# A change to a kernel

A Trainium2 kernel in Tile for eight cores. Each change is traced through the code before it is run; then its result is given, and at the end why.

## The inputs

From the reference program:

~~~python
kernel_name = 'mk_macaron_d1_jaxref_r8_a2d548'
~~~

The reference program's inputs, by name, type and shape, before any split over the cores:

~~~text
L0_attn_x: bfloat16 [16, 256, 128]
L0_attn_ln_w: bfloat16 [128]
L0_attn_ln_b: bfloat16 [128]
L0_attn_wq: bfloat16 [16, 128, 8]
L0_attn_wk: bfloat16 [16, 128, 8]
L0_attn_wv: bfloat16 [16, 128, 8]
L0_attn_wo: bfloat16 [128, 128]
L0_ffn_ln1_weight: bfloat16 [128]
L0_ffn_ln1_bias: bfloat16 [128]
L0_ffn_ln2_weight: bfloat16 [128]
L0_ffn_ln2_bias: bfloat16 [128]
L0_ffn_qkv_weight: bfloat16 [256, 128]
L0_ffn_proj_weight: bfloat16 [128, 128]
L0_ffn_router_weight: bfloat16 [128, 8]
L0_ffn_moe_w1: bfloat16 [8, 128, 512]
L0_ffn_moe_w2: bfloat16 [8, 512, 128]
~~~

## The kernel

This version passes the check below. Lines that stand in the diff are not repeated here, as marked.

~~~python
import numpy as np
import ml_dtypes
from contextlib import ExitStack
from concourse import bass, mybir
BF = mybir.dt.bfloat16
F32 = mybir.dt.float32
I32 = mybir.dt.int32
ALU = mybir.AluOpType
ACTF = mybir.ActivationFunctionType
AX = mybir.AxisListType
ET = mybir.EngineType
GROUPS = [list(range(8))]
EPS = 1e-5
NEG = -1.0e9
ISQ8 = 1.0 / (8.0 ** 0.5)
CAP = 1280.0
LO, HI = 1.0e-15, 1.0e15
LNEXP = "natural_log_exp_and_others"
def input_shard_spec():
    return {"L0_attn_x": (None, ("core_a", "core_b", "hbm"), None)}
class K:
    pass
def bc(ap, axis, n):
    u = ap.unsqueeze(axis)
    shape = list(u.shape)
    shape[axis] = n
    return u.broadcast_to(shape)
def const_table():
    p = np.arange(128)
    f = np.arange(128)
    cols = {}
    cols["ident"] = (f[None] == p[:, None])
    cols["kmask"] = ((f[None] >> 4) == ((p[:, None] >> 3) & 7))
    cols["vmask"] = ((f[None, :64] >> 3) == (p[:, None] >> 4))
    cols["cneg"] = np.where(f[None, :16] < (p[:, None] & 15), NEG, 0.0)
    cols["rmask"] = (f[None, :4] == (p[:, None] >> 5))
    i, r4, b8 = p >> 5, (p >> 3) & 3, p & 7
    t = 32 * r4 + 4 * b8 + i
    cols["tri"] = (t[:, None] <= t[None, :])
    cols["lt"] = ((f[None] >> 3) == (p[:, None] >> 3)) & (f[None] > p[:, None])
    cols["ssum"] = (f[None, :16] == (p[:, None] >> 3))
    cols["ga"] = ((f[None] >> 3) > (p[:, None] & 15))
    cols["gb"] = ((f[None] >> 3) == (p[:, None] & 15))
    cols["ones"] = np.ones((128, 1))
    cols["cm"] = (f[None, :8] > (p[:, None] >> 4))
    off, o = {}, 0
    for n, a in cols.items():
        off[n] = (o, o + a.shape[1])
        o += a.shape[1]
    return np.concatenate([np.asarray(a, np.float32) for a in cols.values()], 1).astype(ml_dtypes.bfloat16), off
def setup(k):
    nc, cp, ins = k.nc, k.const, k.ins
    tab, off = const_table()
    dram = nc.inline_tensor(tab, name="ctab")
    xt = k.work.tile([128, 4, 128], BF, name="xt")
    qk = cp.tile([128, 2, 128], BF, name="qkraw")
    ct = cp.tile([128, tab.shape[1]], BF, name="ctab_sb")
    lnb = cp.tile([128, 6], BF, name="lnb")
    pw = cp.tile([128, 128], BF, name="pwraw")
    k.wr = cp.tile([128, 8], BF, name="wr")
    k.w1 = cp.tile([128, 8, 512], BF, name="w1")
    k.w2 = cp.tile([128, 8, 4, 128], BF, name="w2")
    names = ["L0_ffn_ln1_weight", "L0_ffn_ln1_bias", "L0_ffn_ln2_weight", "L0_ffn_ln2_bias", "L0_attn_ln_w", "L0_attn_ln_b"]
    def lnload(q, j):
        q.dma_start(out=lnb[:, j : j + 1], in_=ins[names[j]].rearrange("(p o) -> p o", o=1))
    def wload(e):
        nc.sync.dma_start(out=k.w1[:, e : e + 2, :], in_=ins["L0_ffn_moe_w1"][e : e + 2].rearrange("e h f -> h e f"))
        nc.sync.dma_start(out=k.w2[:, e : e + 2, :, :], in_=ins["L0_ffn_moe_w2"][e : e + 2].rearrange("e (t p) h -> p e t h", p=128))
    nc.sync.dma_start(out=xt[:].rearrange("p a b -> p (a b)"), in_=ins["L0_attn_x"].rearrange("s (b i) h -> (s b) (i h)", i=4))
    nc.scalar.dma_start(out=ct[:], in_=dram[:, :])
    for n, (a, b) in off.items():
        setattr(k, n, ct[:, a:b])
    nc.sync.dma_start(out=qk[:], in_=ins["L0_ffn_qkv_weight"].rearrange("(a p) h -> p a h", p=128))
    lnload(nc.sync, 0)
    lnload(nc.sync, 1)
    nc.sync.dma_start(out=pw[:], in_=ins["L0_ffn_proj_weight"][:, :])
    wload(0)
    lnload(nc.sync, 2)
    lnload(nc.sync, 3)
    nc.sync.dma_start(out=k.wr[:], in_=ins["L0_ffn_router_weight"][:, :])
    for e in (2, 4, 6):
        wload(e)
    k.awo = cp.tile([128, 128], BF, name="awo")
    nc.sync.dma_start(out=k.awo[:], in_=ins["L0_attn_wo"][:, :])
    lnload(nc.sync, 4)
    lnload(nc.sync, 5)
    k.aw = []
    for n in ["L0_attn_wq", "L0_attn_wk", "L0_attn_wv"]:
        t = cp.tile([128, 16, 8], BF, name=n + "_s")
        nc.sync.dma_start(out=t[:], in_=ins[n].rearrange("h p e -> p h e"))
        k.aw.append(t[:].rearrange("p h e -> p (h e)"))
    k.wqm = cp.tile([128, 4, 128], BF, name="wqm")
    nc.gpsimd.memset(k.wqm[:], 0.0)
    for hh in range(4):
        o = k.wqm[:, hh, :].rearrange("p (g x e) -> p g x e", x=4, e=8)[:, :, hh, :]
        nc.gpsimd.tensor_copy(o, k.aw[0].rearrange("p (g x e) -> p g x e", x=4, e=8)[:, :, hh, :])
    k.wsrc = cp.tile([128, 512], BF, name="wsrc")
# ... lines 98 to 103 stand in the diff
    nc.scalar.preload_act_table_set(LNEXP)
    k.lnv = cp.tile([128, 6], F32, name="lnv")
    nc.gpsimd.tensor_copy(k.lnv[:, 0:2], lnb[:, 0:2])
    k.wqkv = cp.tile([128, 4, 64], BF, name="wqkv")
    def early():
        for a in range(2):
            pt = k.bank(6 + a, [128, 128], BF, "wt")
            nc.tensor.transpose(pt[:], qk[:, a, :], k.ident)
            nc.vector.tensor_copy(
                k.wqkv[:, :, 32 * a : 32 * a + 32].rearrange("p x (v d) -> p v x d", v=4),
                pt[:].rearrange("p (v x d) -> p v x d", v=4, x=4),
            )
    def late():
        nc.gpsimd.tensor_copy(k.lnv[:, 2:6], lnb[:, 2:6])
        k.wp = cp.tile([128, 2, 128], BF, name="wp")
        pwp = cp.tile([128, 2, 64], BF, name="pwperm")
        nc.gpsimd.tensor_copy(pwp[:].rearrange("p j (v d) -> p j v d", v=8), pw[:].rearrange("p (v j d) -> p j v d", v=8, j=2))
        pt = k.bank(6, [128, 2, 128], BF, "wt")
        for j in range(2):
            for p in range(2):
                nc.tensor.transpose(pt[64 * p : 64 * p + 64, j, :], pwp[:, j, :], k.ident)
        nc.scalar.copy(k.wp[:], pt[:])
        cmf = cp.tile([128, 1], F32, name="cmf")
        nc.gpsimd.tensor_copy(cmf[:], k.cm[:, bass.ds(k.pid, 1)])
        k.cmf = cmf
    def late2():
        k.gmat = cp.tile([128, 128], BF, name="gmat")
        nc.vector.scalar_tensor_tensor(k.gmat[:], k.gb, k.cmf[:], k.ga, ALU.mult, ALU.add)
    k.early, k.late, k.late2 = early, late, late2
    return xt
def warm(k, bank, n, cols=512, src=None):
    if k.safe:
        return
    t = k.bank(bank, [128, 512], F32, "warm")
    for _ in range(n):
        k.nc.tensor.matmul(t[:, 0:cols], k.wsrc[:, 0:128], (k.wsrc if src is None else src)[:, 0:cols], start=True, stop=True)
def affine_evac(k, dst, src, col, on_act):
    w, b = k.lnv[:, col : col + 1], k.lnv[:, col + 1 : col + 2]
    if on_act:
# ... lines 143 to 149 stand in the diff
    st = k.small.tile([128, 4, 6], F32, name=name + "st", tag="st")
# ... lines 151 to 156 stand in the diff
        V.tensor_scalar(n[:, i, :], src[i], mv[:, i, 0:1], rr[:, i : i + 1], ALU.subtract, ALU.mult)
    def norm(q):
# ... lines 159 to 166 stand in the diff
    for q in range(2):
        for p in range(2):
# ... lines 169 to 180 stand in the diff
    k.nc.scalar.activation(r0[:], mv[:, :, 1], ACTF.Ln, bias=k.eps[:, 0:1], scale=1.0)
    k.nc.scalar.activation(r0[:], r0[:], ACTF.Exp, scale=-0.5)
    return r0
def neg_row_max(k, kx, qt):
    nc, wk = k.nc, k.work
    nm = wk.tile([128, 2, 2, 128], BF, name="nm", tag="nm")
    for p in range(2):
        sS = k.bank(4 + p, [128, 2, 128], F32, "sS")
        nc.tensor.matmul(sS[:], k.cmS, bc(k.ident, 1, 2), start=True, stop=False)
        for b in range(8):
            nc.tensor.matmul(
                sS[32 * (b % 4) : 32 * (b % 4) + 32, b // 4, :],
                qt[64 * p : 64 * p + 64, b].rearrange("h j s -> h (j s)"),
                kx[64 * p : 64 * p + 64, b].rearrange("h a t -> h (a t)"),
                start=False, stop=(b >= 4), tile_position=(64 * p, 32 * (b % 4)),
            )
        mx = k.small.tile([128, 2, 8], F32, name="mx", tag="mx")
        nc.vector.tensor_reduce(mx[:], sS[:].rearrange("h g (a t) -> h g a t", a=8), AX.X, ALU.max)
# ... lines 199 to 219 stand in the diff
        pt = k.bank(q, [128, 2, 128], BF, "pt")
        for p in range(2):
            T.transpose(pt[:, p, :], n[:, 2 * q + p, :], k.ident)
        lt = wk.tile([128, 2, 8, 16], BF, name="ltr", tag="ltr%d" % q)
        affine_evac(k, lt[:], pt[:].rearrange("h p (s b) -> h p b s", b=8), 0, q == 0)
        lts.append(lt)
        warm(k, 6, 2, 256)
    kvs, qts = [], []
    for q in range(2):
        kvX = k.bank(2 + q, [128, 2, 128], F32, "kvX")
        qY = k.bank(4 + q, [128, 2, 128], F32, "qY")
        for x in range(2):
            for p in range(2):
                T.matmul(kvX[64 * p : 64 * p + 64, x, :], k.wqkv[:, 2 + x, :], lts[q][:, p].rearrange("h b s -> h (b s)"), start=True, stop=True)
        for x in range(2):
            for p in range(2):
                T.matmul(qY[64 * p : 64 * p + 64, x, :], k.wqkv[:, x, :], lts[q][:, p].rearrange("h b s -> h (b s)"), start=True, stop=True)
        kv = wk.tile([128, 2, 8, 16], BF, name="kv", tag="kv%d" % q)
        V.tensor_copy(kv[:].rearrange("h x b t -> h x (b t)"), kvX[:])
        qt = wk.tile([128, 8, 2, 16], BF, name="qt", tag="qt%d" % q)
        A.activation(qt[:].rearrange("h b j s -> h j b s"), qY[:].rearrange("h j (b s) -> h j b s", s=16), ACTF.Copy, scale=ISQ8)
        kvs.append(kv)
        qts.append(qt)
# ... lines 243 to 249 stand in the diff
    km = bc(k.kmask.rearrange("h (a t) -> h a t", t=16), 1, 8)
    cm = bc(bc(k.cneg, 1, 2), 1, 8)
    pTs, vxts = [], []
    for q in range(2):
        kx = wk.tile([128, 8, 8, 16], BF, name="kx", tag="kx%d" % q)
        V.tensor_tensor(kx[:], bc(kvs[q][:, 0], 2, 8), km, ALU.mult)
        pT = wk.tile([128, 2, 8, 32], BF, name="pT", tag="pT%d" % q)
        if k.safe:
            nm = neg_row_max(k, kx, qts[q])
        for p in range(2):
            sT = k.bank((6 + p) if q == 0 else p, [128, 8, 32], F32, "sT")
            T.matmul(sT[:], k.ident, cm, start=True, stop=False)
            for b in range(8):
                T.matmul(
                    sT[:, b, :],
                    kx[64 * p : 64 * p + 64, b].rearrange("h a t -> h (a t)"),
                    qts[q][64 * p : 64 * p + 64, b].rearrange("h j s -> h (j s)"),
                    start=False, stop=(b == 7 and not k.safe),
                )
            if k.safe:
                for g in range(2):
                    T.matmul(sT[:, 4 * g : 4 * g + 4, :], nm[:, p, g, :], k.ident, start=False, stop=(g == 1))
            A.activation(pT[:, p], sT[:], ACTF.Exp)
        pTs.append(pT)
    for q in range(2):
        vxt = wk.tile([128, 8, 8, 16], BF, name="vxt", tag="vxt%d" % q)
        V.tensor_tensor(vxt[:], bc(kvs[q][:, 1], 2, 8), km, ALU.mult)
        vxts.append(vxt)
    psls, psos, rls, ots = [], [], [], []
    vxs = []
    psvs = []
    for q in range(2):
        psv = k.bank(2 + q, [128, 8, 128], BF, "psv")
        for b in range(8):
            T.transpose(psv[:, b, :], vxts[q][:, b].rearrange("h a t -> h (a t)"), k.ident)
        psl = k.bank(5 if q == 0 else 7, [128, 8, 32], F32, "psl")
        for p in range(2):
            T.matmul(psl[64 * p : 64 * p + 64], k.vmask, pTs[q][:, p], start=True, stop=True)
        rl = wk.tile([128, 8, 32], F32, name="rl", tag="rl%d" % q)
        A.activation(rl[:], psl[:], ACTF.Ln)
        A.activation(rl[:], rl[:], ACTF.Exp, scale=-1.0)
        vx = wk.tile([128, 8, 128], BF, name="vx", tag="vx%d" % q)
        V.tensor_copy(vx[:], psv[:])
        rls.append(rl)
        vxs.append(vx)
    psps = [None] * 4
    def hres(i):
        psps[i] = k.bank(i, [128, 128], F32, "psp")
        T.matmul(psps[i][:], k.ident, h[:, i, :], start=True, stop=False)
    hres(0)
    hres(1)
    for q in range(2):
        pso = k.bank(4 if q == 0 else 6, [128, 8, 32], F32, "pso")
        for p in range(2):
            for b in range(8):
                T.matmul(pso[64 * p : 64 * p + 64, b, :], vxs[q][:, b, 64 * p : 64 * p + 64], pTs[q][:, p, b, :], start=True, stop=True)
# ... lines 306 to 313 stand in the diff
        for p in range(2):
            i = 2 * q + p
            for j in range(2):
                T.matmul(
                    psps[i][:],
                    ots[q][64 * p : 64 * p + 64, 16 * j : 16 * j + 16, :].rearrange("h s b -> h (s b)"),
# ... lines 320 to 372 stand in the diff
    sel = k.small.tile([128, 4, 8], BF, name="sel", tag="sel")
# ... lines 374 to 397 stand in the diff
    V.tensor_scalar(w2h[:], th[:], -0.25, 0.25, ALU.mult, ALU.add)
    V.tensor_scalar(th[:], th[:], 0.5, None, ALU.mult)
    wa = k.small.tile([128, 4, 8], F32, name="wa", tag="wa")
    V.tensor_tensor(wa[:], lg[:], m8[:, :, 0:1].broadcast_to([128, 4, 8]), ALU.is_ge)
    V.tensor_tensor(wa[:], wa[:], bc(th[:], 2, 8), ALU.mult)
    wb = k.small.tile([128, 4, 8], F32, name="wb", tag="wb")
    V.tensor_tensor(wb[:], sel[:], bc(w2h[:], 2, 8), ALU.mult)
    V.tensor_tensor(wa[:], wa[:], wb[:], ALU.add)
    pre = k.small.tile([128, 5, 8], BF, name="pre", tag="pre")
    V.memset(pre[:, 0, :], 0.0)
# ... lines 408 to 456 stand in the diff
        pt = k.bank(a, [128, 2, 128], BF, "pta")
        for i2 in range(2):
            T.transpose(pt[:, i2, :], n[:, 2 * a + i2, :], k.ident)
        lt = wk.tile([128, 4, 2, 32], BF, name="lta", tag="ltr%d" % a)
        affine_evac(k, lt[:].rearrange("h x i c -> h i x c"), pt[:].rearrange("h i (x c) -> h i x c", c=32), 4, a == 0)
        lts.append(lt[:].rearrange("h x i c -> h x (i c)"))
    r0 = rstd0(k, mv)
    if not k.safe:
        warm(k, 6, 2, 256)
    pk = k.bank(4, [128, 2, 2, 2, 64], F32, "pk")
    pv = k.bank(0, [128, 4, 128], F32, "pv")
    qxs, kTs, vas, kms = [], [], [], []
    for s in range(2):
        for a in range(2):
            T.matmul(pk[:, s, :, a, :], k.aw[1], lts[a][:, 2 * s : 2 * s + 2, :], start=True, stop=True)
        pq = [k.bank(2 - s, [128, 2, 2, 2, 64], F32, "pq"), k.bank(3, [128, 2, 2, 2, 64], F32, "pq")]
        for hh in range(4):
            for a in range(2):
                T.matmul(pq[hh // 2][:, hh % 2, :, a, :], k.wqm[:, hh, :], lts[a][:, 2 * s : 2 * s + 2, :], start=True, stop=True)
        kT = wk.tile([128, 256], BF, name="kT", tag="kT%d" % s)
        qx = wk.tile([128, 2, 512], BF, name="qx", tag="qx%d" % s)
        f1 = lambda ap: ap.rearrange("h s t a c -> h (s t a c)")
        A.copy(kT[:], pk[:, s].rearrange("h t a c -> h (t a c)"))
        if s == 0:
            V.tensor_scalar(qx[:, 0, :], f1(pq[0][:]), ISQ8, None, ALU.mult)
            A.activation(qx[:, 1, :], f1(pq[1][:]), ACTF.Copy, scale=ISQ8)
        else:
            for x in range(2):
                V.tensor_scalar(qx[:, x, :], f1(pq[x][:]), ISQ8, None, ALU.mult)
        for t in (2 * s, 2 * s + 1):
            for a in range(2):
                T.matmul(pv[64 * a : 64 * a + 64, t, :], lts[a][:, t, :], k.aw[2], start=True, stop=True)
        va = wk.tile([128, 2, 16, 9], BF, name="va", tag="va%d" % s)
        G.memset(va[:, :, :, 8:9], 1.0)
        A.copy(va[:, :, :, 0:8], pv[:, 2 * s : 2 * s + 2].rearrange("p t (h d) -> p t h d", d=8))
        km = wk.tile([128, 4, 256], BF, name="kmr", tag="kmr%d" % s)
        kTs.append(kT)
        qxs.append(qx[:].rearrange("h x c -> h (x c)").rearrange("h (n c) -> h n c", n=4))
        vas.append(va)
        kms.append(km)
    def kmask(u):
        s, r = u // 4, u % 4
        if r:
            V.tensor_scalar(kms[s][:, r, :], kTs[s][:], k.rmask[:, r : r + 1], None, ALU.mult)
    kmask(1)
    kmask(2)
# ... lines 503 to 510 stand in the diff
    ons = [wk.tile([128, 2, 16, 8], BF, name="on", tag="on%d" % s) for s in range(2)]
    es = {}
    if k.safe:
        mxa = wk.tile([128, 4, 16], F32, name="mxa", tag="mxa")
        for s in range(2):
            for r in range(4):
                ro = slice(32 * r, 32 * r + 32)
                for t in range(2):
                    nk = 128 * (t + 1)
                    pM = k.bank(5 if (r + t) % 2 == 0 else 0, [128, 4, 256], F32, "pM")
                    for hh in range(4):
                        T.matmul(pM[:, hh, 0:nk], qxs[s][ro, hh, 128 * t : 128 * t + 128], kTs[s][ro, 0:nk], start=(hh % 2 == 0), stop=False, tile_position=(32 * r, 0))
                        T.matmul(pM[:, hh, nk - 128 : nk], k.trm[:], k.ident, start=False, stop=(hh % 2 == 1))
                    V.tensor_reduce(mxa[:, 2 * s + t, 4 * r : 4 * r + 4], pM[:, :, 0:nk], AX.X, ALU.max)
        nma = wk.tile([128, 4, 16], BF, name="nma", tag="nma")
        V.tensor_scalar(nma[:], mxa[:], -1.0, None, ALU.mult)
    def shift(u, pS):
        s, r = u // 4, u % 4
        for hh in range(4):
            T.matmul(pS[:, 256 * hh : 256 * hh + 128], k.ident, k.trm[:], start=False, stop=False)
            for t in range(2):
                neg = nma[:, 2 * s + t, 4 * r + hh : 4 * r + hh + 1].broadcast_to([128, 128])
                T.matmul(pS[:, 256 * hh + 128 * t : 256 * hh + 128 * t + 128], neg, k.ident, start=False, stop=(t == 1 and hh % 2 == 1))
        for hh in range(4):
            neg = nma[:, 2 * s + 1, 4 * r + hh : 4 * r + hh + 1].broadcast_to([128, 128])
            T.matmul(pS[:, 1024 + 128 * hh : 1152 + 128 * hh], k.ident, k.trm[:], start=False, stop=False)
            T.matmul(pS[:, 1024 + 128 * hh : 1152 + 128 * hh], neg, k.ident, start=False, stop=(hh == 3))
    def scores(u):
        s, r = u // 4, u % 4
        qx = qxs[s]
        pS = k.bank(5 if u % 2 == 0 else 0, [128, 1536], F32, "pS")
        if r == 0:
            lhs, rhs, tp = kTs[s][0:32, :], qx[0:32], dict(tile_position=(0, 0))
        else:
            lhs, rhs, tp = kms[s][:, r, :], qx, {}
        for h2 in range(2):
            T.matmul(pS[:, 512 * h2 : 512 * h2 + 512].rearrange("p (h c) -> p h c", h=2), lhs[:, 0:128], rhs[:, 2 * h2 : 2 * h2 + 2, :], start=True, stop=not k.safe, **tp)
        T.matmul(pS[:, 1024:1536].rearrange("p (h c) -> p h c", h=4), lhs[:, 128:256], rhs[:, :, 128:256], start=True, stop=not k.safe, **tp)
        if k.safe:
            shift(u, pS)
        ex = k.expp.tile([128, 1536], BF, name="ex", tag="ex")
        if u == 7:
            A.activation(ex[:, 0:1024], pS[:, 0:1024], ACTF.Exp)
            A.activation(ex[:, 1024:1536], pS[:, 1024:1536], ACTF.Exp)
        else:
            A.activation(ex[:], pS[:], ACTF.Exp)
        eA = ex[:, 0:1024].rearrange("p (h c) -> p h c", h=4)
        eB = ex[:, 1024:1536].rearrange("p (h c) -> p h c", h=4)
        es[u] = (eA, eB)
    def masks(u):
        eA, eB = es[u]
        V.tensor_tensor(eA[:, :, 0:128], eA[:, :, 0:128], tri, ALU.mult)
        V.tensor_tensor(eB, eB, tri, ALU.mult)
    def pvmm(u):
        s, r = u // 4, u % 4
        eA, eB = es[u]
        po, va = pos[s], vas[s]
        for hh in range(4):
            hd = 4 * r + hh
            T.matmul(po[:, 0, hd, :], eA[:, hh, 0:128], va[:, 0, hd, :], start=True, stop=True)
        for hh in range(4):
            hd = 4 * r + hh
            T.matmul(po[:, 1, hd, :], eA[:, hh, 128:256], va[:, 0, hd, :], start=True, stop=False)
            T.matmul(po[:, 1, hd, :], eB[:, hh, :], va[:, 1, hd, :], start=False, stop=True)
    def normalise(s, h0, h1):
        po = pos[s]
# ... lines 577 to 583 stand in the diff
        for t in range(2):
            T.transpose(pt2[:, t, :], ons[s][:, t].rearrange("p h d -> p (h d)"), k.ident)
        V.tensor_copy(ot[:, :, s, :, :].rearrange("p i t c -> p t i c"), pt2[:].rearrange("p t (i c) -> p t i c", i=4))
    scores(0)
    scores(1)
    for u in range(8):
        if u < 6:
            scores(u + 2)
        masks(u)
        if u < 3:
            kmask(u + 5)
        pvmm(u)
        if u == 4:
            normalise(0, 0, 16)
        if u == 5:
# ... lines 599 to 611 stand in the diff
        inc = cc.remote_dma_broadcast_einops(dst, src, remote_sem=recv, rearrange=pattern, sizes={"b": 8})
        cc.wait_inc(recv, inc, acquire=[dst])
# ... lines 614 to 634 stand in the diff
    k.nc, k.tc, k.ins = nc, tc, ins
    out = outs[0]
    with ExitStack() as es:
# ... lines 638 to 644 stand in the diff
        def bank(b, shape, dt, name):
            k.nb += 1
            return k.psum.tile(shape, dt, name="%s_%d" % (name, k.nb), offset=2048 * b)
        k.bank = bank
        k.pid = nc.gpsimd.partition_id()
        k.safe = False
        with tc.manual_schedule(engines={ET.PE, ET.Activation, ET.DVE}):
            xt = setup(k)
            layers(k, xt, out, (k.early, k.late, k.late2))
        rerun = nc.values_load(k.flag[0:1, 0:1], min_val=0, max_val=1)
        with tc.If(rerun > 0):
            k.safe = True
            k.cmS = k.const.tile([128, 8, 16], BF, name="cmS")
            nc.vector.tensor_copy(k.cmS[:], bc(k.cneg, 1, 8))
            k.cmS = k.cmS[:].rearrange("p a s -> p (a s)")
            k.trm = k.const.tile([128, 128], BF, name="trm")
            nc.vector.tensor_scalar(k.trm[:], k.tri, -NEG, NEG, ALU.mult, ALU.add)
            layers(k, xt, out, (None, None, None))
~~~

## The check

Each version is built for the chip and then run in the instruction-level simulator with its race detector on. The run must end, and the outputs must be finite and agree with the reference within bounds. A version can fail by a data race, a semaphore race, a deadlock, NaN or inf, wrong values, a read of memory that it has not written, or a refusal by the build. The simulator fills memory that was never written with NaN and refuses most reads of bytes that still belong to an earlier tile. Tile gives a tile its slot at its first write; tiles of one tag take their slots in the order in which the code first writes them, while other ready work may be reordered; a deadlock over slots is found when the kernel is built. The race detector takes semaphore waits and drains, with what follows from them, as order. Queue order serves between TensorE's matmuls and transposes, except in the row-tile case below; on another engine it does not order a compute instruction's write after an earlier compute instruction's read, whatever the distance. It also counts as data races, when nothing orders them, two engines on one PSUM bank and 32-partition quadrant, reads included; two matmuls from different row tiles of one tiling mode into one bank and quadrant; and two Pool instructions in which different Q7 cores both read or both write the same 16 partitions, the cores being counted from each operand's start partition. A wait on an engine's compute instruction covers its earlier compute instructions. Most reads of SBUF or PSUM bytes last written under another tensor's name are refused, padding included.

## Change 1, to the kernel above

~~~diff
--- before.py
+++ after.py
@@ -98,6 +98,8 @@
     nc.vector.memset(k.wsrc[:], 0.0)
     warm(k, 4, 8)
     k.bad = []
+    k.mhalf = cp.tile([128, 2], F32, name="mhalf")
+    nc.gpsimd.memset(k.mhalf[:], -0.5)
     k.eps = cp.tile([128, 2], F32, name="epsc")
     nc.vector.memset(k.eps[:, 0:1], EPS)
     nc.vector.memset(k.eps[:, 1:2], EPS * EPS)
@@ -143,7 +145,7 @@
         k.nc.scalar.activation(dst, src, ACTF.Identity, bias=b, scale=w)
     else:
         k.nc.vector.tensor_scalar(dst, src, w, b, ALU.mult, ALU.add)
-def layernorm(k, src, mv, n, fused, name, split, mid=None):
+def layernorm(k, src, mv, n, fused, name, split, mid=None, after=None):
     nc = k.nc
     V, A = nc.vector, nc.scalar
     j = 1 if fused else 0
@@ -151,6 +153,10 @@
     rr = k.small.tile([128, 4], F32, name=name + "rr", tag="rr")
     nmr = k.small.tile([128, 2], F32, name=name + "nmr", tag="nmr")
     def rstd(q):
+        if split:
+            k.nc.gpsimd.tensor_scalar(rr[:, 2 * q : 2 * q + 2], mv[:, 2 * q : 2 * q + 2, 1], EPS, None, ALU.add)
+            k.nc.gpsimd.tensor_tensor(rr[:, 2 * q : 2 * q + 2], rr[:, 2 * q : 2 * q + 2], k.mhalf[:], ALU.pow)
+            return
         A.activation(rr[:, 2 * q : 2 * q + 2], mv[:, 2 * q : 2 * q + 2, 1], ACTF.Ln, bias=k.eps[:, j : j + 1], scale=(1.0 + EPS) if fused else 1.0)
         A.activation(rr[:, 2 * q : 2 * q + 2], rr[:, 2 * q : 2 * q + 2], ACTF.Exp, scale=-0.5)
     def norm_dve(i):
@@ -159,8 +165,9 @@
         i = 2 * q + 1
         if split:
             V.scalar_tensor_tensor(nmr[:, q : q + 1], mv[:, i, 0:1], -1.0, rr[:, i : i + 1], ALU.mult, ALU.mult)
+            norm_dve(2 * q)
             A.activation(n[:, i, :], src[i], ACTF.Identity, bias=nmr[:, q : q + 1], scale=rr[:, i : i + 1])
-            norm_dve(2 * q)
+            after(q)
         else:
             norm_dve(2 * q)
             norm_dve(i)
@@ -169,12 +176,13 @@
             V.bn_stats(st[:, 2 * q + p, :], src[2 * q + p])
         for p in range(2):
             V.bn_aggr(mv[:, 2 * q + p, :], st[:, 2 * q + p, :])
-        if q == 0:
-            rstd(0)
+        if q == 0 or split:
+            rstd(q)
     if mid is not None:
         mid()
     norm(0)
-    rstd(1)
+    if not split:
+        rstd(1)
     norm(1)
 def rstd0(k, mv):
     r0 = k.small.tile([128, 4], F32, name="r0", tag="r0")
@@ -199,21 +207,28 @@
         for g in range(2):
             nc.vector.tensor_scalar(nm[:, p, g, :].rearrange("h (a t) -> h a t", a=8), bc(mx[:, g, :], 2, 16), -1.0, None, ALU.mult)
     return nm
-def check(k, rl, name):
-    shape = list(rl.shape)
-    t = k.const.tile([shape[0], 2] + shape[1:], BF, name="bad" + name)
-    k.nc.gpsimd.tensor_scalar(t[:, 0], rl, LO, 0.0, ALU.is_gt, ALU.is_equal)
-    k.nc.gpsimd.tensor_scalar(t[:, 1], rl, HI, 0.0, ALU.is_lt, ALU.is_equal)
-    k.bad.append(t[:].rearrange("p a b c -> p (a b c)"))
-def ffn(k, xt, tag, early=None, late=None, late2=None):
+def check(k, rls, name):
+    G = k.nc.gpsimd
+    n = rls[0].shape[1]
+    t = k.small.tile([128, 2 * len(rls), n], BF, name="ck" + name, tag="ck%d" % n)
+    for j, rl in enumerate(rls):
+        G.tensor_scalar(t[:, 2 * j], rl, LO, None, ALU.is_gt)
+        G.tensor_scalar(t[:, 2 * j + 1], rl, HI, None, ALU.is_lt)
+    m = len(rls)
+    while m:
+        G.tensor_tensor(t[:, 0:m], t[:, 0:m], t[:, m : 2 * m], ALU.mult)
+        m //= 2
+    b = k.const.tile([128, n], BF, name="bad" + name)
+    G.tensor_scalar(b[:], t[:, 0], 0.0, None, ALU.is_equal)
+    k.bad.append(b)
+def ffn(k, xs, tag, send, early=None, late=None, late2=None):
     nc, wk = k.nc, k.work
     V, A, G, T = nc.vector, nc.scalar, nc.gpsimd, nc.tensor
     mv = k.small.tile([128, 4, 2], F32, name="mv", tag="mv")
     n = wk.tile([128, 4, 128], BF, name="n", tag="n")
-    src = [xt[:, i, :] for i in range(4)]
-    if tag == "2" and not k.safe:
-        warm(k, 5, 4, src=xt.rearrange("p a b -> p (a b)"))
-    layernorm(k, src, mv, n, True, "l0", False, mid=early)
+    if tag == "2":
+        warm(k, 5, 14, 128, src=xs[0])
+    layernorm(k, xs, mv, n, True, "l0", False, mid=early)
     warm(k, 5, 3, 256)
     lts = []
     for q in range(2):
@@ -243,7 +258,7 @@
     r0 = rstd0(k, mv)
     h = wk.tile([128, 4, 128], BF, name="h", tag="h")
     for i in range(4):
-        G.tensor_scalar(h[:, i, :], xt[:, i, :], mv[:, i, 0:1], r0[:, i : i + 1], ALU.subtract, ALU.mult)
+        G.tensor_scalar(h[:, i, :], xs[i], mv[:, i, 0:1], r0[:, i : i + 1], ALU.subtract, ALU.mult)
     if late is not None:
         late()
     warm(k, 7, 4, 512)
@@ -306,8 +321,6 @@
         ot = wk.tile([128, 32, 8], BF, name="ot", tag="ot%d" % q)
         V.tensor_tensor(ot[:].rearrange("h m b -> h b m"), pso[:], rls[q][:], ALU.mult)
         ots.append(ot)
-        if not k.safe:
-            check(k, rls[q][:], "f%s%d" % (tag, q))
     hres(2)
     hres(3)
     for q in range(2):
@@ -320,53 +333,45 @@
                     k.wp[64 * p : 64 * p + 64, j, :],
                     start=False, stop=(j == 1),
                 )
+    A.preload_act_table(ACTF.Gelu)
     src2 = [t[:] for t in psps]
     mv2 = k.small.tile([128, 4, 2], F32, name="mv2", tag="mv")
     n2 = wk.tile([128, 4, 128], BF, name="n2", tag="n")
-    layernorm(k, src2, mv2, n2, False, "l2", True)
-    warm(k, 7, 6, 512)
-    A.preload_act_table(ACTF.Gelu)
-    xT = wk.tile([128, 4, 128], BF, name="xT", tag="xT")
-    pt2 = k.bank(4, [128, 4, 128], BF, "pt2")
-    for q in range(2):
-        for p in range(2):
-            T.transpose(pt2[:, 2 * q + p, :], n2[:, 2 * q + p, :], k.ident)
-        affine_evac(k, xT[:, 2 * q : 2 * q + 2, :], pt2[:, 2 * q : 2 * q + 2, :], 2, False)
-        warm(k, 7, 2, 512)
-    pr = k.bank(5, [128, 5, 8], F32, "pr")
-    counted = tag == "2" and not k.safe
-    if counted:
-        parts = [t[:, c : min(c + 128, t.shape[1])] for t in k.bad for c in range(0, t.shape[1], 128)]
-        for j, t in enumerate(parts):
-            T.matmul(pr[0 : t.shape[1], 4, 0:1], t, k.ones, start=(j == 0), stop=(j == len(parts) - 1))
+    xTs, p1s, acts = [], {}, {}
     lg = k.small.tile([128, 4, 8], F32, name="lg", tag="lg")
     acc = wk.tile([128, 4, 128], F32, name="acc", tag="acc")
-    xTf = xT[:].rearrange("h a b -> h (a b)")
-    x1 = wk.tile([128, 4, 128], BF, name="x1", tag="x1")
-    def h1(e, f2):
-        slot = 6 if f2 == 0 else 4
-        p1 = k.bank(slot, [128, 2, 512], F32, "p1")
-        for f in range(2):
-            ft = 2 * f2 + f
-            T.matmul(p1[:, f, :], k.w1[:, e, 128 * ft : 128 * ft + 128], xTf, start=True, stop=True)
-        return p1
-    acts = [None] * 8
-    def gelu(e, f2, p1):
-        if f2 == 0:
-            acts[e] = k.actp.tile([128, 4, 512], BF, name="act", tag="act")
-        A.activation(acts[e][:, 2 * f2 : 2 * f2 + 2, :], p1[:], ACTF.Gelu)
-    def ymm(py, e, i, fts):
-        for ft in fts:
-            T.matmul(py, acts[e][:, ft, 128 * i : 128 * i + 128], k.w2[:, e, ft, :], start=(ft == 0), stop=(ft == 3))
-    p10 = h1(0, 0)
-    for i in range(4):
-        T.matmul(pr[:, i, :], xT[:, i, :], k.wr[:], start=True, stop=True)
-    V.tensor_copy(lg[:], pr[:, 0:4, :])
-    if counted:
-        bad = k.small.tile([128, 1], BF, name="bad", tag="bad")
-        V.tensor_copy(bad[:], pr[:, 4, 0:1])
-    p11 = h1(0, 1)
-    gelu(0, 0, p10)
+    pr = []
+    def h1(it):
+        half, e = it // 8, it % 8
+        p1s[it] = k.bank(6 if it % 2 == 0 else 4, [128, 4, 256], F32, "p1")
+        for ft in range(4):
+            T.matmul(p1s[it][:, ft, :], k.w1[:, e, 128 * ft : 128 * ft + 128], xTs[half], start=True, stop=True)
+    def gelu(it):
+        acts[it] = k.actp.tile([128, 4, 256], BF, name="act", tag="act")
+        A.activation(acts[it][:], p1s[it][:], ACTF.Gelu)
+    def residual(q):
+        for i in (2 * q, 2 * q + 1):
+            V.scalar_tensor_tensor(acc[:, i, :], psps[i][:], 0.5, xs[i], ALU.mult, ALU.add)
+    def after(q):
+        pt2 = k.bank(5 - q, [128, 2, 128], BF, "pt2")
+        for p in range(2):
+            T.transpose(pt2[:, p, :], n2[:, 2 * q + p, :], k.ident)
+        xT = wk.tile([128, 2, 128], BF, name="xT", tag="xT%d" % q)
+        affine_evac(k, xT[:], pt2[:], 2, False)
+        xTs.append(xT[:].rearrange("h a b -> h (a b)"))
+        if q == 0:
+            residual(0)
+            warm(k, 7, 2, 256)
+            h1(0)
+            gelu(0)
+        else:
+            pr.append(k.bank(0, [128, 4, 8], F32, "pr"))
+            for i in range(4):
+                T.matmul(pr[0][:, i, :], xTs[i // 2][:, 128 * (i % 2) : 128 * (i % 2) + 128], k.wr[:], start=True, stop=True)
+            V.tensor_copy(lg[:], pr[0][:])
+            h1(1)
+    warm(k, 7, 5, 512)
+    layernorm(k, src2, mv2, n2, False, "l2", True, after=after)
     m8 = k.small.tile([128, 4, 8], F32, name="m8", tag="m8")
     for i in range(4):
         V.max(m8[:, i, :], lg[:, i, :])
@@ -374,24 +379,16 @@
     V.tensor_tensor(sel[:], lg[:], m8[:, :, 1:2].broadcast_to([128, 4, 8]), ALU.is_ge)
     df = k.small.tile([128, 4], F32, name="df", tag="df")
     V.tensor_tensor(df[:], m8[:, :, 0], m8[:, :, 1], ALU.subtract)
-    for i in range(4):
-        V.scalar_tensor_tensor(acc[:, i, :], psps[i][:], 0.5, xt[:, i, :], ALU.mult, ALU.add)
+    residual(1)
     if late2 is not None:
         late2()
-    pc = k.bank(2, [128, 32], F32, "pc")
+    pc = k.bank(0, [128, 8], F32, "pc")
     for i in range(4):
-        T.matmul(pc[0:16, 0:8], k.ssum, sel[:, i, :], start=(i == 0), stop=(i == 3))
-    nb = 9 if tag == "2" and not k.safe else 8
-    if nb > 8:
-        T.matmul(pc[0:16, 8:9], k.ssum, bad[:], start=True, stop=True)
-    cnt = wk.tile([16, nb], BF, name="cnt", tag="cnt%d" % nb)
-    V.tensor_copy(cnt[:], pc[0:16, 0:nb])
-    cnta = wk.tile([128, nb], BF, name="cnta", tag="cnta%d" % nb)
-    with k.tc.collective(replica_groups=GROUPS, shared_outs=[cnta[:]], sems=1) as cc:
-        (recv,) = cc.sems
-        inc = cc.remote_dma_broadcast_einops(cnta[:], cnt[:], remote_sem=recv, repeat="R p f -> S (R p) f")
-        cc.wait_inc(recv, inc, acquire=[cnta[:]])
-    gelu(0, 1, p11)
+        T.matmul(pc[0:16, :], k.ssum, sel[:, i, :], start=(i == 0), stop=(i == 3))
+    cnt = wk.tile([16, 8], BF, name="cnt", tag="cnt")
+    V.tensor_copy(cnt[:], pc[0:16, :])
+    cnta = wk.tile([128, 8], BF, name="cnta", tag="cnta")
+    allgather(k, cnta[:], cnt[:], "R p f -> S (R p) f")
     th = k.small.tile([128, 4], F32, name="th", tag="th")
     A.activation(th[:], df[:], ACTF.Tanh, scale=0.5)
     w2h = k.small.tile([128, 4], F32, name="w2h", tag="w2h")
@@ -408,49 +405,78 @@
     for i in range(4):
         V.tensor_tensor(pre[:, i + 1, :], pre[:, i, :], sel[:, i, :], ALU.add)
     cw = k.small.tile([128, 4, 8], F32, name="cw", tag="cw")
-    for e in range(8):
-        if e < 7:
-            p10 = h1(e + 1, 0)
-            gelu(e + 1, 0, p10)
-            p11 = h1(e + 1, 1)
-        if e < 7:
-            py = k.bank(e % 2, [128, 4, 128], F32, "py")
-            pys = [py[:, i, :] for i in range(4)]
-            for i in range(4):
-                ymm(pys[i], e, i, range(4))
+    def weights():
+        prk = k.bank(0, [128, 4, 8], F32, "prk")
+        T.matmul(prk[:], k.lt, bc(pre[:, 4, :], 1, 4), start=True, stop=False)
+        T.matmul(prk[:], k.ident, pre[:, 0:4, :], start=False, stop=False)
+        T.matmul(prk[:], k.gmat[:], bc(cnta[:], 1, 4), start=False, stop=True)
+        V.scalar_tensor_tensor(cw[:].rearrange("p a b -> p (a b)"), prk[:].rearrange("p a b -> p (a b)"), CAP, wa[:].rearrange("p a b -> p (a b)"), ALU.is_lt, ALU.mult)
+    pys, outs = {}, [wk.tile([128, 2, 128], BF, name="xo", tag="xo%s%d" % (tag, q)) for q in range(2)]
+    def ymm(it):
+        e = it % 8
+        if it < 14:
+            if it % 2 == 0:
+                pys[it] = k.bank(1 + (it // 2) % 3, [128, 4, 128], F32, "py")
+            py = [pys[it - it % 2][:, 2 * (it % 2) + p, :] for p in range(2)]
+        elif it == 14:
+            py = [t[:, p, :] for t in [k.bank(2, [128, 2, 128], F32, "py")] for p in range(2)]
         else:
-            for i in range(4):
-                ymm(pys[i], e, i, (2, 3))
-        if e == 0:
-            prk = k.bank(3, [128, 4, 8], F32, "prk")
-            T.matmul(prk[:], k.lt, bc(pre[:, 4, :], 1, 4), start=True, stop=False)
-            T.matmul(prk[:], k.ident, pre[:, 0:4, :], start=False, stop=False)
-            T.matmul(prk[:], k.gmat[:], bc(cnta[:, 0:8], 1, 4), start=False, stop=True)
-            if nb > 8:
-                pf = k.bank(2, [128, 16], F32, "pf")
-                T.matmul(pf[0:1, 0:1], k.ones, cnta[:, 8:9], start=True, stop=True)
-            V.scalar_tensor_tensor(cw[:].rearrange("p a b -> p (a b)"), prk[:].rearrange("p a b -> p (a b)"), CAP, wa[:].rearrange("p a b -> p (a b)"), ALU.is_lt, ALU.mult)
-        for i in range(4):
-            V.scalar_tensor_tensor((acc if e < 7 else x1)[:, i, :], pys[i], cw[:, i, e : e + 1], acc[:, i, :], ALU.mult, ALU.add)
-        if e == 0 and nb > 8:
-            k.flag = wk.tile([1, 1], I32, name="flag")
-            V.tensor_scalar(k.flag[:], pf[0:1, 0:1], 0.5, None, ALU.is_gt)
-        if e == 6:
-            pys = [k.bank((3, 1, 2, 0)[i], [128, 128], F32, "pyl")[:] for i in range(4)]
-            for i in (1, 2, 0, 3):
-                ymm(pys[i], 7, i, (0, 1))
-        if e < 7:
-            gelu(e + 1, 1, p11)
+            py = [k.bank(b, [128, 128], F32, "py")[:] for b in (3, 0)]
+        for p in range(2):
+            for ft in range(4):
+                T.matmul(py[p], acts[it][:, ft, 128 * p : 128 * p + 128], k.w2[:, e, ft, :], start=(ft == 0), stop=(ft == 3))
+        return py
+    def combine(it, py):
+        half, e = it // 8, it % 8
+        for p in range(2):
+            i = 2 * half + p
+            V.scalar_tensor_tensor(outs[half][:, p, :] if e == 7 else acc[:, i, :], py[p], cw[:, i, e : e + 1], acc[:, i, :], ALU.mult, ALU.add)
+        if e == 7:
+            send(half, outs[half])
+    gelu(1)
+    held = []
+    for it in range(16):
+        if it + 2 < 16:
+            h1(it + 2)
+        held.append((it, ymm(it)))
+        if it + 2 < 16:
+            gelu(it + 2)
+        if it == 5:
+            weights()
+        if it >= 5 and (it % 2 == 1 or it >= 14):
+            for x in held:
+                combine(*x)
+            held = []
+        if it == 8 and not k.safe:
+            check(k, [r[:].rearrange("h b m -> h (b m)") for r in rls], "f" + tag)
+        if tag == "2" and not k.safe:
+            if it == 11:
+                pb = k.bank(0, [128, 1], F32, "pb")
+                parts = [t[:, c : min(c + 128, t.shape[1])] for t in k.bad for c in range(0, t.shape[1], 128)]
+                for j, t in enumerate(parts):
+                    T.matmul(pb[0 : t.shape[1], :], t, k.ones, start=(j == 0), stop=(j == len(parts) - 1))
+                bad = k.small.tile([128, 1], BF, name="bad", tag="bad")
+                V.tensor_copy(bad[:], pb[:])
+            if it == 12:
+                ps = k.bank(0, [16, 1], F32, "ps")
+                T.matmul(ps[:], k.ssum, bad[:], start=True, stop=True)
+                bsum = wk.tile([16, 1], BF, name="bsum", tag="bsum")
+                V.tensor_copy(bsum[:], ps[:])
+                bada = wk.tile([128, 1], BF, name="bada", tag="bada")
+                allgather(k, bada[:], bsum[:], "R p f -> S (R p) f")
+            if it == 14:
+                pf = k.bank(0, [1, 1], F32, "pf")
+                T.matmul(pf[:], k.ones, bada[:], start=True, stop=True)
+                k.flag = wk.tile([1, 1], I32, name="flag")
+                V.tensor_scalar(k.flag[:], pf[:], 0.5, None, ALU.is_gt)
     A.preload_act_table_set(LNEXP)
-    return x1
-def attention(k, x1r):
+def attention(k, xs, send):
     nc, wk = k.nc, k.work
     V, A, G, T = nc.vector, nc.scalar, nc.gpsimd, nc.tensor
     mv = k.small.tile([128, 4, 2], F32, name="mva", tag="mv")
     n = wk.tile([128, 4, 128], BF, name="na", tag="n")
-    src = [x1r[:, i, :] for i in range(4)]
-    warm(k, 5, 5, src=x1r.rearrange("p a b -> p (a b)"))
-    layernorm(k, src, mv, n, True, "la", False)
+    warm(k, 5, 16, 128, src=xs[0])
+    layernorm(k, xs, mv, n, True, "la", False)
     warm(k, 5, 2, 512)
     lts = []
     for a in range(2):
@@ -503,8 +529,8 @@
     kmask(3)
     res = wk.tile([128, 4, 128], F32, name="res", tag="res")
     for i in range(4):
-        G.tensor_scalar(res[:, i, :], x1r[:, i, :], mv[:, i, 0:1], r0[:, i : i + 1], ALU.subtract, ALU.mult)
-        G.tensor_tensor(res[:, i, :], res[:, i, :], x1r[:, i, :], ALU.add)
+        G.tensor_scalar(res[:, i, :], xs[i], mv[:, i, 0:1], r0[:, i : i + 1], ALU.subtract, ALU.mult)
+        G.tensor_tensor(res[:, i, :], res[:, i, :], xs[i], ALU.add)
     ot = wk.tile([128, 4, 2, 2, 32], BF, name="ota", tag="ota")
     tri = bc(k.tri, 1, 4)
     pos = [k.bank(3, [128, 2, 16, 9], F32, "po"), k.bank(4, [128, 2, 16, 9], F32, "po")]
@@ -577,7 +603,7 @@
         rl = k.small.tile([128, 2, 16], F32, name="rla", tag="rla")
         V.reciprocal(rl[:, :, h0:h1], po[:, :, h0:h1, 8])
         if not k.safe:
-            check(k, rl[:, :, h0:h1], "a%d%d" % (s, h0))
+            check(k, [rl[:].rearrange("p a b -> p (a b)")], "a%d" % s)
         V.tensor_tensor(ons[s][:, :, h0:h1, :], po[:, :, h0:h1, 0:8], bc(rl[:, :, h0:h1], 3, 8), ALU.mult)
     def finish(s):
         pt2 = k.bank(3 + s, [128, 2, 128], BF, "pto")
@@ -599,13 +625,18 @@
             finish(0)
     normalise(1, 0, 16)
     finish(1)
-    x2 = wk.tile([128, 4, 128], BF, name="x2", tag="x2s")
-    pw = [k.bank(x, [128, 2, 128], F32, "pwo") for x in range(2)]
-    for i in range(4):
-        T.matmul(pw[i // 2][:, i % 2, :], ot[:, i].rearrange("p s t c -> p (s t c)"), k.awo[:], start=True, stop=True)
     for x in range(2):
-        V.tensor_tensor(x2[:, 2 * x : 2 * x + 2, :], pw[x][:], res[:, 2 * x : 2 * x + 2, :], ALU.add)
-    return x2
+        pw = k.bank(x, [128, 2, 128], F32, "pwo")
+        for i in range(2):
+            T.matmul(pw[:, i, :], ot[:, 2 * x + i].rearrange("p s t c -> p (s t c)"), k.awo[:], start=True, stop=True)
+        x2 = wk.tile([128, 2, 128], BF, name="x2", tag="x2s%d" % x)
+        V.tensor_tensor(x2[:], pw[:], res[:, 2 * x : 2 * x + 2, :], ALU.add)
+        send(x, x2)
+def allgather(k, dst, src, pattern, sizes=None):
+    with k.tc.collective(replica_groups=GROUPS, shared_outs=[dst], sems=1) as cc:
+        (recv,) = cc.sems
+        inc = cc.remote_dma_broadcast_einops(dst, src, remote_sem=recv, repeat=pattern, sizes=sizes)
+        cc.wait_inc(recv, inc, acquire=[dst])
 def alltoall(k, src, dst, pattern):
     with k.tc.collective(replica_groups=GROUPS, shared_outs=[dst], sems=1) as cc:
         (recv,) = cc.sems
@@ -614,21 +645,25 @@
 def layers(k, xt, out, hooks):
     nc, tc = k.nc, k.tc
     f2 = lambda ap: ap.rearrange("p a b -> p (a b)")
-    x1 = ffn(k, xt[:], "1", *hooks)
-    x1r = k.work.tile([128, 4, 128], BF, name="x1r", tag="x1r")
-    alltoall(k, f2(x1[:]), f2(x1r[:]), "R (S s b) f -> S (s R b) f")
-    x2 = attention(k, x1r[:])
-    x2r = k.work.tile([128, 4, 128], BF, name="x2r", tag="x2r")
-    alltoall(k, f2(x2[:]), f2(x2r[:]), "R (s S b) f -> S (R s b) f")
-    x3 = ffn(k, x2r[:], "2")
-    allx = k.work.tile([128, 8, 512], BF, name="allx", tag="allx")
-    with tc.collective(replica_groups=GROUPS, shared_outs=[allx[:]], sems=1) as cc:
-        (recv,) = cc.sems
-        inc = cc.remote_dma_broadcast_einops(allx[:], f2(x3[:]), remote_sem=recv, repeat="R p f -> S p R f")
-        cc.wait_inc(recv, inc, acquire=[allx[:]])
-    ov = out.rearrange("s (r b i) h -> r s b (i h)", r=8, i=4)
-    for r in range(8):
-        (nc.sync if r % 2 == 0 else nc.scalar).dma_start(out=ov[r], in_=allx[:, r, :])
+    tiles = lambda ts: [t[:, p, :] for t in ts for p in range(2)]
+    rows = [k.work.tile([128, 2, 128], BF, name="x1r", tag="x1r%d" % q) for q in range(2)]
+    back = [k.work.tile([128, 2, 128], BF, name="x2r", tag="x2r%d" % q) for q in range(2)]
+    def to_rows(q, t):
+        alltoall(k, f2(t[:]), f2(rows[q][:]), "R (S s b) f -> S (s R b) f")
+    def to_columns(q, t):
+        alltoall(k, f2(t[:]), f2(back[q][:]), "R (s S b) f -> S (R s b) f")
+    ov = out.rearrange("s (r b q f) h -> q (s r) b (f h)", r=8, b=8, q=2)
+    def store(q, t):
+        every = k.work.tile([128, 8, 256], BF, name="every", tag="every%d" % q)
+        allgather(k, every[:], f2(t[:]), "R (s b) f -> S (s R) b f", sizes={"b": 8})
+        if q == 0:
+            nc.sync.dma_start(out=ov[q], in_=every[:])
+        else:
+            nc.sync.dma_start(out=ov[q, :, 0:4], in_=every[:, 0:4])
+            nc.scalar.dma_start(out=ov[q, :, 4:8], in_=every[:, 4:8])
+    ffn(k, [xt[:, i, :] for i in range(4)], "1", to_rows, *hooks)
+    attention(k, tiles(rows), to_columns)
+    ffn(k, tiles(back), "2", store)
 def kernel(tc, ins, outs):
     nc = tc.nc
     k = K()
@@ -638,7 +673,7 @@
         k.const = es.enter_context(tc.sbuf_pool(name="const", bufs=1))
         k.work = es.enter_context(tc.sbuf_pool(name="work", bufs=1))
         k.small = es.enter_context(tc.sbuf_pool(name="small", bufs=2))
-        k.actp = es.enter_context(tc.sbuf_pool(name="actp", bufs=3))
+        k.actp = es.enter_context(tc.sbuf_pool(name="actp", bufs=7))
         k.expp = es.enter_context(tc.sbuf_pool(name="expp", bufs=4))
         k.psum = es.enter_context(tc.psum_pool(name="psum", bufs=1))
         k.nb = 0
~~~

### Trace

1. Hunks in order.
- `k.mhalf` [128,2] F32, Pool memset.
- `layernorm` gains `after`; with `split`, `rstd` moves to Pool (`ALU.pow`), both `rstd` calls precede `norm(0)`, and `norm_dve(2 * q)` precedes the ScalarE write.
- `check` takes a list, with tags `ck256`/`ck32` and one `bad` tile of n columns.
- `ffn` takes `xs` and `send`. The expert loop becomes 16 half-steps: `p1` in banks 6-7 or 4-5, `py` in 1, 2, 3, then 2, then 3 and 0; `pr`, `pc`, `prk`, `pb`, `ps`, `pf` all use bank 0.
- `attention` takes `xs` and sends halves, with `pw` in banks 0 and 1.
- New `allgather`; `layers` has half-size tiles `x1r`, `x2r`, `every` and two stores.
- `actp` bufs 3 to 7.

2. Is the Pool `rstd` legal and written in time? It reads `mv[:, 2q:2q+2, 1]` (SBUF, from `bn_aggr`), adds EPS, then applies `pow` with `k.mhalf`, giving (var+eps)^-0.5. All operands are F32 [128,2] in SBUF starting at partition 0, so each Q7 core stays on its own partitions and PSUM is not touched. `k.mhalf` is written in `setup`. The Trainium skill does not say whether Pool accepts `pow`; nothing printed refuses it.

3. PSUM reads in the split norm. `norm(0)`: VectorE reads `psps[0]` (bank 0) and ScalarE reads `psps[1]` (bank 1). Then `residual(0)` makes VectorE read bank 1. Could it meet the ScalarE read? Both accesses are to one tensor, and same-bank pairs of two engines within a tensor are serialized by the dependency tracker. Ordered.

4. `after(0)`: `pt2` is in bank 5, VectorE evacuates into `xT0`, `residual(0)` fills acc[0:2], and the warm-up uses bank 7. `h1(0)` takes bank 6 with [128,4,256] F32 = 4096 B, banks 6-7. Each matmul writes 256 fp32: ft 0,1 in bank 6 and ft 2,3 in bank 7, none crossing. `gelu(0)` follows. `after(1)`: `pt2` is in bank 4. `pr` is in bank 0, whose `psps[0]` last use was `residual(0)`, emitted earlier. `h1(1)` takes banks 4-5 after both evacuations. `xTs[0]` exists for it=1, and `xTs[1]` is first needed by `h1(8)` at it=6.

5. ScalarE tables: `preload_act_table(ACTF.Gelu)` now comes before `layernorm`. The only ScalarE activation calls from there are Identity, Gelu and Tanh, because Ln and Exp left the split path. The `rls` and `r0` work precedes it.

6. Could the held combines lock the manual order? Trips by hand:
- it=0: `h1(2)` needs banks 6-7, freed by `gelu(0)`; `ymm(0)` opens bank 1; `gelu(2)`.
- it=2 and it=4 open banks 2 and 3. `psps[2]` and `psps[3]` were last read by `residual(1)`, before the loop.
- it=5: `ymm(5)`, `gelu(7)`, `weights()`, then combines 0 to 5.
- `gelu(7)` is the eighth act tile with bufs=7; it needs acts[0], already read by `ymm(0)`.
- it=6 reopens bank 1, whose combines are emitted. it=7 combines 6 and 7 and sends half 0.
- it=8: bank 2; it=10: bank 3, combined at 11; it=12: bank 1, combined at 13.
- it=14: bank 2, combined at 9. it=15: bank 3 (combined at 11) and bank 0 (`pf`, read by the `k.flag` line at it=14).
Each wait points backward in the printed order. No cycle appears.

7. Does `start=True` of a later group damage earlier data in a shared `py` bank? The Trainium skill's PSUM page says `first_mm` clears bits over the bank, not data. Each [128,128] group runs ft 0..3 to completion before the next starts, so finished sums stay. `prk` is one group with start, middle and stop. `pc` writes only partitions 0-15, and only those are read.

8. Bank 0 chain: `pr` copied to `lg`; `pc` to `cnt`; `prk` to `cw`; `pb` to `bad`; `ps` to `bsum`; `pf` to flag. Every reader is emitted before the next tile.

9. `check` arithmetic. For ffn, t is [128,4,256]: slots rl0>LO, rl0<HI, rl1>LO, rl1<HI. m=2 multiplies 0:2 by 2:4, and m=1 multiplies 0 by 1, so slot 0 is the AND of four. `is_equal` 0 marks bad. For attention, m=1. The whole `rla` is read; both calls are `normalise(s, 0, 16)`, so all 32 columns are written. NaN compares false and is marked.

10. Counting at it=11: `k.bad` holds f1 (256), a0 (32), a1 (32) and f2 (256, emitted at it=8), so 6 parts. The first has 128 columns, so `start` covers all partitions of `pb`, and [128,1] is fully written. `ps` is [16,1], gathered to [128,1]; `pf` is [1,1]. Does the tensor engine stall for ever on `bada` at it=14? Its gather sends `bsum`, copied at it=12, on all cores alike. It ends.

11. Output mapping. `"s (r b q f) h -> q (s r) b (f h)"`: r step is 8*4*128=4096 elements and s step is 32768=8*4096, so (s r) merges to 128. `every` has partition s*8+R, then b, then 256 values for i=2q, 2q+1. The source partition is (s b), as in the old `ov[r]` store. Rows agree, and the two q halves are disjoint. The q=1 store splits b at 4, covering all 8.

12. The gather `"R (s b) f -> S (s R) b f"` splits the source partition into s and b. The DMA page warns that a non-leading dim stepping partitions mis-addresses. Is that emitted? The lowering is not printed. Each source row may also stay as dim 0, so the text fixes no failure. This stays the least supported place.

13. Half all-to-alls: the partition patterns are unchanged; only the free size goes 512 to 256. `rows[q]` and `back[q]` are fully written before reads through `acquire=[dst]`. `xs[i]` maps to tile i//2, column i%2, matching `outs[half][:, p, :]`. Warm-ups read xs[0] at 128 columns, its exact width.

14. Safe branch: hooks are None, `k.gmat` and `k.cmf` remain, and checks and flag are skipped. Under free ordering, half 1 needs `pt2` in bank 4, first written before any p1 tile there. As in step 6, acts[7] needs acts[0] read by `ymm(0)`, which does not need `prk`, so `pr` and then `prk` are likely reachable.

15. Space: act tiles are 7*2048=14336 B against 3*4096=12288 B, and `every` totals 8192 B as `allx` did. Growth is small.

16. Weighing: no certain fault is found. The riskiest new accesses are the reordered gather of step 12 and the bank-0 reuse at it=15, the latter closed by the `V.tensor_scalar(k.flag[:], pf[:], ...)` line emitted before it. The expectation is a pass, with doubt left on Pool `pow` and the gather's lowering.

Verdict before the run: it passes the check (chance of passing: 75 in 100).

### Result

The version passed the check.

## Why change 1 passed

A near version deadlocked:

~~~text
concourse.bass_interp.DeadlockException: Deadlock detected!
Tile pr_34_475 (needed by I-476, InstMatmult from kernel.py::366) is waiting for a slot of tag 'offset=0 bytes=2048 bufs=1 align_bytes=32' of pool 'psum' (bufs=1); all of that tag's slots are held by psp_23_369.
If the tiles on a line above must be live at the same time, raise bufs= for their tag or give some of them another tag.
If tiles on the same bytes must be live at the same time, give one of them other bytes, for example with offset= or a larger ring window.
Core 0, ins I-477, InstMatmult from kernel.py::366 deadlocked waiting for instruction I-476, InstMatmult from kernel.py::366 to start in instruction I-477
[cut]
~~~

From that version to this one:

~~~diff
--- before.py
+++ after.py
@@ -350,4 +350,7 @@
         acts[it] = k.actp.tile([128, 4, 256], BF, name="act", tag="act")
         A.activation(acts[it][:], p1s[it][:], ACTF.Gelu)
+    def residual(q):
+        for i in (2 * q, 2 * q + 1):
+            V.scalar_tensor_tensor(acc[:, i, :], psps[i][:], 0.5, xs[i], ALU.mult, ALU.add)
     def after(q):
         pt2 = k.bank(5 - q, [128, 2, 128], BF, "pt2")
@@ -358,4 +361,5 @@
         xTs.append(xT[:].rearrange("h a b -> h (a b)"))
         if q == 0:
+            residual(0)
             warm(k, 7, 2, 256)
             h1(0)
@@ -376,6 +380,5 @@
     df = k.small.tile([128, 4], F32, name="df", tag="df")
     V.tensor_tensor(df[:], m8[:, :, 0], m8[:, :, 1], ALU.subtract)
-    for i in range(4):
-        V.scalar_tensor_tensor(acc[:, i, :], psps[i][:], 0.5, xs[i], ALU.mult, ALU.add)
+    residual(1)
     if late2 is not None:
         late2()
~~~

The place most likely to break is PSUM bank 0. In the changed `ffn`, `after(1)` allocates `pr` with `k.bank(0, [128, 4, 8], F32, "pr")`, while bank 0 still holds `psps[0]`, the projection result that the residual add needs. The pool has `bufs=1`, and TensorE, ScalarE and VectorE follow the written order under `manual_schedule`.

The line that keeps it right is `residual(0)`, emitted in `after(0)` before `pr` is first written. It reads `psps[0]` and `psps[1]` for the last time, so bank 0 can be released. `residual(1)` reads banks 2 and 3 later, before the loop opens `py` tiles there.

In the near version all four residual reads stood after the `df` line. That line needs `m8`, `m8` needs `lg`, and `lg` is copied from `pr`. So `pr` waited for the release of `psp`, whose last reader stood behind the consumers of `pr`. The message says this: tile `pr_34_475` waits for the slot at `offset=0 bytes=2048`, held by `psp_23_369`. The rule, from the message and from the order of the code, is that a bank's last reader must not stand behind a consumer of the next tile on its engine when the order is fixed.

The trace in hindsight. Step 4 decided it: it names bank 0 and says that the last use of `psps[0]` is `residual(0)`, emitted earlier. Step 16 ranks the later reuse of bank 0 at it=15 above this one.

Step 12's "may also stay as dim 0" and step 2's `pow` were left open without printed support; the pass settles that the build and the simulator accept both, not what a chip does. Step 14 rests partly on free ordering in the safe branch; whether any run took that branch is not shown.

Step 6 holds on a recount where it says "it=15: bank 3 (combined at 11)". Banks 1, 2 and 3 rotate by it//2 up to it=13: bank 3 opens at it=4 and it=10, and these tiles are combined at 5 and 11.

Step 4 has one false clause, that `xTs[1]` is first needed by `h1(8)` at it=6. The `pr` matmuls for i=2 and i=3 read `xTs[i // 2]`, which is `xTs[1]`, already in `after(1)`. This does no harm, because `xTs.append` and the `affine_evac` that writes the tile stand before them.

To carry over. When a fixed-order kernel gives a PSUM bank to a new tile earlier than before, check that the old tile's last reader is emitted before the new tile's first write, and does not stand behind a consumer of the new tile.
